# A change to a kernel

A Trainium2 kernel in raw Bass. Each change is traced through the code before it is run; then its result is given, and at the end why.

## The inputs

The reference program's inputs, by name, type and shape:

~~~text
x: float32 [4, 256, 256]
ctx_512: float32 [4, 256, 64]
mask_SxS2_bk1: bool [256, 256]
mask_BxS2_bf0: bool [4, 256]
L0_attn_wq: float32 [256, 2048]
L0_attn_wk: float32 [256, 512]
L0_attn_wv: float32 [256, 512]
L0_attn_wo: float32 [2048, 256]
L0_xattn_Wq: float32 [64, 64]
L0_xattn_bq: float32 [64]
L0_xattn_Wk: float32 [64, 64]
L0_xattn_bk: float32 [64]
L0_ffn_weight: float32 [256, 256]
L0_ffn_scale: float32 [256]
L0_ffn_expert_masks: float32 [32, 256, 256]
L0_ffn_router_w: float32 [32, 256]
~~~

## The kernel

This version passes the check below. Parts that the changes do not touch are left out, as marked.

~~~python
import concourse.bass as bass
from concourse import mybir
from contextlib import ExitStack
B, S, H = 4, 256, 256
NH, NG, D = 16, 4, 128
HG = NH // NG
CHUNK, NCH, TOPK = 32, 8, 4
E_N = 32
CTX = 64
P = 128
KC = H // P
TT = S // P
NT = B * TT
STEPS = NG * 2
SEGS = NT + E_N - 1
SEG_ROWS = (SEGS + 1) // 4
ROW = 264
# ... lines 18 to 21 left out
NCAND = NCH - 1
USES = {0: ["K", "Q", "V0", "V1"], 1: ["Q"], 2: ["K", "Q"], 3: ["Q"],
        4: ["K", "Q"], 5: ["Q"], 6: ["K", "Q"], 7: ["Q"]}
USE0 = {l: sum(len(USES[m]) for m in range(l)) for l in range(9)}
ROPE0 = {l: sum(u in ("K", "Q") for m in range(l) for u in USES[m]) for l in range(9)}
N_USE, N_ROPE, PRE = USE0[8], ROPE0[8], 3
# ... lines 28 to 36 stand in the diff
        def sb(name, shape, dt=fp32):
            return ctx.enter_context(nc.sbuf_tensor(name, shape, dt))
        def pb(name, shape, dt=fp32):
# ... lines 40 to 51 stand in the diff
        xscore = sb("xscore", [P, NT, ROW])
        xnrow = sb("xnrow", [P, TT, H])
        xnT_hi = sb("xnT_hi", [P, KC, S], f32r)
        xnT_lo = sb("xnT_lo", [P, KC, S], f32r)
        qs = sb("qs", [P, 2, 2, 2, S])
        qt, swap = qs[:, 0], qs[:, 1]
        kt = sb("kt", [P, 2, S + NCH])
        values = sb("values", [P, TT, NG * D])
        pp = sb("pp", [P, 4, 384])
        probs, pT = pp[:, 0:2], pp[:, 2:4]
        oT_hi = sb("oT_hi", [P, 2, S], f32r)
        oT_lo = sb("oT_lo", [P, 2, S], f32r)
        tab_sb = sb("tab_sb", [P, 4, S])
        cos_sb, sin_sb, cosq_sb, sinq_sb = (tab_sb[:, i] for i in range(4))
        con_all = sb("con_all", [P, 256 + P])
        con, id_sb = con_all[:, 0:256], con_all[:, 256:256 + P]
        id_bf = sb("id_bf", [P, P], bf16)
        ct_bf = sb("ct_bf", [P, 3, P], bf16)
        cau_bf, tri_bf = ct_bf[:, 0], ct_bf[:, 1:3]
        post = sb("post", [P, TT, H])
        bias_x = sb("bias_x", [P, TT, H], bf16)
        smask_sb = sb("smask_sb", [P, TT, S], u8)
        kmask_sb = sb("kmask_sb", [P, B, S], u8)
        small = sb("small", [P, 512])
        xw_all = sb("xw_all", [CTX, 2 * CTX + 2])
        xw_sb = xw_all[:, 0:2 * CTX].rearrange("p (a n) -> p a n", a=2)
        xb_sb = xw_all[:, 2 * CTX:2 * CTX + 2]
        ffn_sb = sb("ffn_sb", [P, KC * H + KC * E_N])
# ... lines 80 to 99 stand in the diff
        iota_j = con[:, 104:104 + SEGS]
        bound = con[:, 144:151]
        tile_no = con[:, 152:159]
        eps2, neg_half2 = con[:, 176:178], con[:, 178:180]
        token = con[:, 160:168]
        nm = [small[:, 4 * i:4 * i + 4] for i in range(2)]
# ... lines 106 to 122 left out
        lnm, lsum = small[:, 200:202], small[:, 202:204]
# ... lines 124 to 126 left out
        ot = banks[:, 6]
        y_flat = banks[:, 7]
        y = y_flat.rearrange("p (t n) -> p t n", t=TT)
        sums_flat = banks[:, :, :].rearrange("p b n -> p (b n)")[:, 2 * 512 - H:2 * 512 + (NT - 1) * H]
        x0_loaded, cross_loaded, masks_loaded = sem("x0_loaded"), sem("cross_loaded"), sem("masks_loaded")
        weight_loaded = [sem(f"weight_loaded{i}") for i in range(len(SLICES))]
        w_hi_ready, w_lo_ready = sem("w_hi_ready"), sem("w_lo_ready")
        normed_rows_ready, xnT_in_bank, xnT_hi_ready, xnT_lo_ready = sem("normed_rows_ready"), sem("xnT_in_bank"), sem("xnT_hi_ready"), sem("xnT_lo_ready")
        proj_filled, proj_read_by_act, proj_read_by_dve = sem("proj_filled"), sem("proj_read_by_act"), sem("proj_read_by_dve")
        sin_part_ready, rotation_done, chunk_sums_ready = sem("sin_part_ready"), sem("rotation_done"), sem("chunk_sums_ready")
        recips_ready = sem("recips_ready")
        scores_ready, row_min_ready, exp_ready, probs_ready = sem("scores_ready"), sem("row_min_ready"), sem("exp_ready"), sem("probs_ready")
        probsT_in_bank, probsT_ready = sem("probsT_in_bank"), sem("probsT_ready")
        product_in_bank, oT_hi_ready, oT_lo_ready, output_added = sem("product_in_bank"), sem("oT_hi_ready"), sem("oT_lo_ready"), sem("output_added")
        dve_softmax, dve_ternary, dve_norm, dve_post = sem("dve_softmax"), sem("dve_ternary"), sem("dve_norm"), sem("dve_post")
        x1_ready, x1_normed, x2_ready, cross_scored = sem("x1_ready"), sem("x1_normed"), sem("x2_ready"), sem("cross_scored")
        cross_max_ready, cross_exp_ready, x2_normed, x2T_in_bank = sem("cross_max_ready"), sem("cross_exp_ready"), sem("x2_normed"), sem("x2T_in_bank")
# ... lines 144 to 150 stand in the diff
        var_eps_ready, var_eps2_ready = sem("var_eps_ready"), sem("var_eps2_ready")
        stats_ready, rstd_ready, stats2_ready, rstd2_ready = sem("stats_ready"), sem("rstd_ready"), sem("stats2_ready"), sem("rstd2_ready")
# ... lines 153 to 159 stand in the diff
        def bank(l, name):
            return (PRE + USE0[l] + USES[l].index(name)) % 2
        def rope(b, l, name):
            return PRE + N_ROPE * b + ROPE0[l] + (0 if name == "K" or l % 2 else 1)
        def need(eng, s, n):
            if not isinstance(n, int) or n > 0:
# ... lines 166 to 171 left out
        def w(name, part):
            t = w_hi if part == 0 else w_lo
            return t[:, SLICES.index(name), :]
        PARTS = ((0, 0), (0, 1), (1, 0))
        def load_row(engine, table, r):
            return nc.values_load_multi_w_load_instructions(
                seg_i[0:1, table, bass.ds(4 * r, 4)], engines=[engine], min_val=0, max_val=((NT - 1) * H, E_N - 1, (NT - 1) * P)[table],
                skip_runtime_bounds_check_because="a tile is a count of at most NT - 1 edges, and an expert lies below E_N as the last edge does")[1]
        block = ctx.enter_context(nc.Block())
        def read_back(eng, m):
            eng.dma_start(xscore[:, 2 * m:2 * m + 2, :], scratch[2 * m * P:2 * (m + 1) * P].rearrange("(i p) n -> p i n", p=P)).then_inc(back[m], 16)
        @block.sync
        def _(sp):
# ... lines 185 to 188 left out
            def load_w(i):
                sp.dma_start(raw[SLICES[i]], wsrc[SLICES[i]]).then_inc(weight_loaded[i], 16)
            sp.dma_start(rows[:, 0:TT, 0:H], xr[:, 0:TT]).then_inc(x0_loaded, 16)
            load_w(0)
            load_w(1)
            sp.dma_start(tab_sb[:, :, :].rearrange("p a s -> p (a s)"), tables).then_inc(tables_loaded, 16)
            for i in range(2, len(SLICES)):
# ... lines 196 to 211 stand in the diff
        @block.gpsimd
        def _(pool):
            def inverse_std(mv_, rstd_, s_in, n, s_out, s_add):
                pool.wait_ge(s_in, n)
                nc.gpsimd.tensor_tensor(rstd_, mv_[:, :, 1], eps2, ALU.add).then_inc(s_add, 1)
                pool.wait_ge(s_add, n)
                nc.gpsimd.tensor_tensor(rstd_, rstd_, neg_half2, ALU.pow).then_inc(s_out, 1)
            def rotate(i, r, n_, width, dst):
                sw = swap[:, i % 2, 0:width, :]
                pool.wait_ge(proj_read_by_act, n_ + 1)
                nc.gpsimd.tensor_tensor(sw, sw, (sin_sb if width == 1 else sinq_sb)[:, :].unsqueeze(1).to_broadcast([P, width, S]), ALU.mult).then_inc(sin_part_ready, 1)
                pool.wait_ge(proj_read_by_dve, r + 1)
                pool.wait_ge(sin_part_ready, r + 1)
                nc.gpsimd.tensor_tensor(dst, dst, sw, ALU.add).then_inc(rotation_done, 1)
# ... lines 226 to 228 left out
            pool.dma_start(smask_sb[:, :, :], smask.rearrange("(t p) s -> p t s", p=P)).then_inc(key_masks_loaded, 16)
            pool.dma_start(kmask_sb[:, :, :].rearrange("p b s -> p (b s)"),
                           kmask.rearrange("b s -> (b s)").rearrange("(a n) -> a n", a=1).to_broadcast([P, B * S])).then_inc(key_masks_loaded, 16)
            pool.dma_start(ffn_sb[:, :], ffw).then_inc(ffn_loaded, 16)
            pool.dma_start(fs_sb[:, :], ffscale.rearrange("(a n) -> a n", a=1).to_broadcast([P, H])).then_inc(ffn_loaded, 16)
            pool.wait_ge(tables_loaded, 16)
# ... lines 235 to 243 stand in the diff
                                r = rope(b, l, name)
                                i = PRE + ROPE0[l] + (0 if name == "K" or l % 2 else 1)
                                n_ = use(b, l, name)
                                if name == "K":
                                    g = (l // 2 + 1) % NG
                                    rotate(i, r, n_, 1, kt[:, g % 2:g % 2 + 1, 0:S])
                                else:
                                    rotate(i, r, n_, 2, qt[:, l % 2])
                    if l == 0:
                        pool.wait_ge(masks_loaded, 32 * (b + 1))
# ... lines 254 to 260 stand in the diff
                        inverse_std(mv2, rstd2, stats2_ready, 2 * (b - 1) + (1 if l == 1 else 2), rstd2_ready, var_eps2_ready)
                    if not first and l == 2:
                        cross_scores(b - 1)
            def cross_scores(p):
                pool.wait_ge(x1_normed, p + 1)
                if isinstance(p, int) and p == 0:
                    pool.wait_ge(setup_by_act, 8)
                nc.gpsimd.tensor_tensor(post[:, :, :], post[:, :, :], xscore[:, bass.ds(TT * p, TT), 0:S], ALU.mult).then_inc(cross_scored, 1)
                pool.wait_ge(cross_scored, 2 * p + 1)
                pool.wait_ge(mask_bias_ready, 2 * p + 2)
                nc.gpsimd.tensor_tensor(post[:, :, :], post[:, :, :], bias_x[:, :, :], ALU.add).then_inc(cross_scored, 1)
# ... lines 272 to 275 left out
            nc.gpsimd.memset(bias_x[:, :, :], 0.0).then_inc(tl["zeros"], 1)
            for i in range(NT):
                if i == 0:
                    pool.wait_ge(tl["places"], 1)
                nc.gpsimd.indirect_dma_start(scratch, bass.IndirectOffsetOnAxis(slot_u[:, i:i + 1], 0),
                                             rows[:, i, :], None).then_inc(tl["scattered"], 16)
            pool.wait_ge(tl["tokens"], 1)
            for i in range(NT):
                pool.wait_ge(tl["finished"], i + 1)
                nc.gpsimd.indirect_dma_start(out, bass.IndirectOffsetOnAxis(tok_u[:, i:i + 1], 0),
                                             xscore[:, i, 0:H], None).then_inc(tl["written"], 16)
            pool.wait_ge(tl["written"], 16 * NT)
        @block.scalar
        def _(act):
            act.dma_start(con_all[:, :], consts).then_inc(consts_loaded, 16)
            act.dma_start(xw_all[:, :], xw).then_inc(cross_loaded, 16)
            act.dma_start(ctx_sb, ctxT).then_inc(cross_loaded, 16)
            def split_hi(i):
                act.wait_ge(weight_loaded[i], 16)
                nc.scalar.activation(w_hi[:, i, :], raw[SLICES[i]], ACT.Copy).then_inc(w_hi_ready, 1)
            def copy_ot(dst, s_):
                nc.scalar.activation(dst, ot[:, :], ACT.Copy).then_inc(s_, 1)
            def halves(i, r, n_, bk, width):
# ... lines 299 to 301 left out
                nc.scalar.activation(swap[0:64, i % 2, 0:width, :], src[64:128], ACT.Copy)
                nc.scalar.activation(swap[64:128, i % 2, 0:width, :], src[0:64], ACT.Copy).then_inc(proj_read_by_act, 1)
# ... lines 304 to 312 left out
            spare = [sc[:, 2, :], sc[:, 3, :], y[:, :, :].rearrange("p t n -> p (t n)"), ot[:, :]]
            for i in range(4):
                act.wait_ge(setup_by_pe, i + 1)
                nc.scalar.activation(xqk[:, i % 2, (i // 2) * 512:(i // 2 + 1) * 512], spare[i][0:CTX, :], ACT.Identity,
                                     bias=xb_sb[:, i % 2:i % 2 + 1]).then_inc(setup_by_act, 1)
            for i in range(NT // 2):
                act.wait_ge(setup_by_pe, 5 + i)
                nc.scalar.activation(xscore[:, 2 * i:2 * i + 2, 0:S], spare[i].rearrange("p (t n) -> p t n", t=2), ACT.Copy,
                                     scale=CTX ** -0.5).then_inc(setup_by_act, 1)
# ... lines 322 to 324 left out
            def body(b, first, last):
                for l in range(STEPS):
# ... lines 327 to 336 left out
                    if l == 5 and not last:
                        act.wait_ge(xnT_in_bank, b + 2)
                        nc.scalar.activation(xnT_hi[:, :, :].rearrange("p k s -> p (k s)"), proj[:, bank(6, "K"), :], ACT.Copy).then_inc(xnT_hi_ready, 1)
                    if not (first and l == 0):
# ... lines 341 to 343 left out
                        nc.scalar.activation(pT[:, :, :], sc[:, 2 * qq:2 * qq + 2, 0:384], ACT.Copy).then_inc(probsT_ready, 1)
# ... lines 345 to 347 left out
                    for h in range(2):
                        nc.scalar.activation(probs[:, h, 0:P], sc[:, 2 * q + h, 0:P], ACT.Exp, bias=nm[q][:, h:h + 1],
                                             scale=-1.0, accum_out=sums[q][:, h:h + 1])
                        last_i = nc.scalar.activation(probs[:, h, P:384], sc[:, 2 * q + h, P:384], ACT.Exp,
                                                      bias=nm[q][:, 2 + h:3 + h], scale=-1.0, accum_out=sums[q][:, 2 + h:3 + h])
# ... lines 353 to 357 left out
                    if not (first and l == 0) and not (last and l == 7):
                        product_hi()
                    act.wait_ge(recips_ready, v + 1)
                    for h in range(2):
                        nc.scalar.activation(probs[:, h, 0:P], probs[:, h, 0:P], ACT.Copy, scale=rsum[q][:, h:h + 1])
                        last_i = nc.scalar.activation(probs[:, h, P:384], probs[:, h, P:384], ACT.Copy, scale=rsum[q][:, 2 + h:3 + h])
# ... lines 364 to 366 left out
                    if first and l in LATE_HI:
                        split_hi(LATE_HI[l])
                    if l == 0:
                        for i, name in enumerate(("V0", "V1")):
                            act.wait_ge(proj_filled, use(b, 0, name) + 1)
                            nc.scalar.activation(values[:, i, :], proj[:, bank(0, name), :], ACT.Copy).then_inc(proj_read_by_act, 1)
                    if not first and l != 6 and not (last and l == 7):
                        post_act(b - 1, l)
            def post_act(p, l):
# ... lines 376 to 384 left out
                if l == 7:
                    act.wait_ge(expert_ready, p + 1)
                    for t in range(TT):
                        i = nc.scalar.activation(logit[:, t, :], logit[:, t, :], ACT.Exp, bias=lnm[:, t:t + 1],
                                                 accum_out=lsum[:, t:t + 1])
# ... lines 390 to 394 left out
            nc.scalar.activation(pT[:, :, :], sc[:, 2:4, 0:384], ACT.Copy).then_inc(probsT_ready, 1)
# ... lines 396 to 400 left out
                post_act(B - 1, l)
            act.wait_ge(tl["scattered"], 16 * NT)
            for m in range(1, NT // 2, 2):
                read_back(act, m)
            act.wait_ge(tl["expert_columns"], 1)
            nc.scalar.activation(expT[:, 0:4 * P], proj[:, 0], ACT.Copy)
# ... lines 407 to 414 stand in the diff
                return nc.vector.tensor_tensor(out_, a, b_, op)
            def carrier():
                dve.sem_inc(pace, 1)
            class Chain:
                def __init__(self, s, per):
                    self.s, self.per, self.base, self.n = s, per, 0, 0
# ... lines 421 to 432 left out
            def split_lo(i):
                dve.wait_ge(w_hi_ready, i + 1)
                nc.vector.tensor_tensor(w_lo[:, i, :], raw[SLICES[i]], w_hi[:, i, :].bitcast(fp32), ALU.subtract).then_inc(w_lo_ready, 1)
# ... lines 436 to 443 left out
            def row_apply(src, dst, mv_, rstd_, done):
                for t in range(TT):
                    i = nc.vector.tensor_scalar(dst[:, t, :], src[:, t, :], mv_[:, t, 0:1], rstd_[:, t:t + 1], ALU.subtract, ALU.mult)
# ... lines 447 to 449 left out
            def norm_stats(b):
# ... lines 451 to 455 left out
                row_stats(ln, rows[:, bass.ds(TT * b, TT), 0:H], bn, mv, stats_ready)
            def norm_apply(b):
                need(dve, xnT_in_bank, b)
                dve.wait_ge(rstd_ready, b + 1)
                row_apply(rows[:, bass.ds(TT * b, TT), 0:H], xnrow, mv, rstd, normed_rows_ready)
            def xt_lo(bank_):
                return nc.vector.tensor_tensor(xnT_lo[:, :, :].rearrange("p k s -> p (k s)"), bank_,
                                               xnT_hi[:, :, :].rearrange("p k s -> p (k s)").bitcast(fp32), ALU.subtract).then_inc(xnT_lo_ready, 1)
            def times_cos(n_, bk, width, dst):
                dve.wait_ge(proj_read_by_act, n_ + 1)
                tt(dst, proj[:, bk, 0:width * S].rearrange("p (h s) -> p h s", h=width),
                   (cos_sb if width == 1 else cosq_sb)[:, :].unsqueeze(1).to_broadcast([P, width, S]), ALU.mult).then_inc(proj_read_by_dve, 1)
            def chunk_sums(g, r):
                dve.wait_ge(rotation_done, r + 1)
                nc.vector.tensor_reduce(kt[:, g % 2, S:S + NCH], kt[:, g % 2, 0:S].rearrange("p (n c) -> p n c", c=CHUNK),
                                        AX.X, ALU.add).then_inc(chunk_sums_ready, 1)
# ... lines 472 to 481 left out
            xt_lo(ot[:, :])
# ... lines 483 to 493 left out
            def ternary():
                dve.wait_ge(ffn_loaded, 32)
                nc.vector.tensor_scalar(tern_flat, tern_flat, 2.0, 1.0, ALU.mult, ALU.min).then_inc(dve_ternary, 1)
                dve.wait_ge(dve_ternary, 1)
                nc.vector.tensor_scalar(tern_flat, tern_flat, -1.0, 12582912.0, ALU.max, ALU.add).then_inc(dve_ternary, 1)
# ... lines 499 to 505 stand in the diff
                q = l % 2
                s2 = sc[:, 2 * q:2 * q + 2, :]
                sm.at(v * SM_N)
                dve.wait_ge(scores_ready, v + 1)
                sm.count(tt(gate[:, :, 0:NCAND], cand.unsqueeze(1).to_broadcast([P, 2, NCAND]), s2[:, :, 384:384 + NCAND], ALU.subtract))
# ... lines 511 to 519 left out
                sm(nc.vector.scalar_tensor_tensor(selb[:, :, 0:NCAND], mark[:, :, 0:NCAND], PICKED, ncand.unsqueeze(1).to_broadcast([P, 2, NCAND]),
                                                  ALU.is_lt, ALU.mult), carry=True)
                for h in range(2):
                    view = s2[:, h, P:384].rearrange("p (n c) -> p n c", c=CHUNK)
                    i = nc.vector.tensor_tensor_reduce(out=view, in0=view, in1=selb[:, h].unsqueeze(2).to_broadcast([P, NCH, CHUNK]),
                                                       scale=1.0, scalar=3.0e38, op0=ALU.add, op1=ALU.min, accum_out=nm[q][:, 2 + h:3 + h])
# ... lines 526 to 529 left out
            def ot_lo(v1):
                dve.wait_ge(oT_hi_ready, v1 + 1)
                tt(oT_lo[:, :, :].rearrange("p k s -> p (k s)"), ot[:, :], oT_hi[:, :, :].rearrange("p k s -> p (k s)").bitcast(fp32),
                   ALU.subtract).then_inc(oT_lo_ready, 1)
            def body(b, first, last):
                for l in range(STEPS):
# ... lines 536 to 545 left out
                    if not first and l == 7:
# ... lines 547 to 552 left out
                    if not (first and l == 0):
# ... lines 554 to 556 left out
                    if first and l == 0:
                        ternary()
                    if first and l in LATE_LO:
                        split_lo(LATE_LO[l])
                    if l == 4 and not last:
                        norm_apply(b + 1)
                    if not first:
                        post_dve(b - 1, l)
                    if l == 3 and not last:
                        norm_stats(b + 1)
            POST_N = 7
# ... lines 568 to 573 stand in the diff
                nc.vector.tensor_copy(logit, ot[:, 0:TT * E_N].rearrange("p (t e) -> p t e", t=TT)).then_inc(logits_read, 1)
            def post_dve(p, l):
                base = p * POST_N
                r2 = rows[:, bass.ds(TT * p, TT), 0:H]
                if l == 1:
                    dve.wait_ge(output_added, STEPS * (p + 1))
                    tt(r2, r2, y[:, :, :], ALU.add).then_inc(x1_ready, 1)
# ... lines 581 to 583 left out
                if l == 0:
                    if isinstance(p, int) and p == 0 or not isinstance(p, int):
                        dve.wait_ge(key_masks_loaded, 32)
                    tt(bias_x[:, :, :], smask_sb[:, :, :], kmask_sb[:, bass.ds(p, 1), :].to_broadcast([P, TT, S]), ALU.max).then_inc(mask_bias_ready, 1)
                    dve.wait_ge(mask_bias_ready, 2 * p + 1)
                    nc.vector.tensor_scalar(bias_x[:, :, :], bias_x[:, :, :], NEG, None, ALU.mult).then_inc(mask_bias_ready, 1)
                if l == 2:
                    dve.wait_ge(rstd2_ready, 2 * p + 1)
                    row_apply(r2, post, mv2, rstd2, x1_normed)
                    if isinstance(p, int) and p == B - 1:
                        dve.wait_ge(x1_normed, B)
                        tt(post[:, :, :], post[:, :, :], xscore[:, TT * p:TT * (p + 1), 0:S], ALU.mult).then_inc(cross_scored, 1)
                        dve.wait_ge(cross_scored, 2 * p + 1)
                        for t in range(TT):
                            i = nc.vector.tensor_tensor_reduce(out=post[:, t, :], in0=post[:, t, :], in1=bias_x[:, t, :], scale=1.0,
                                                               scalar=2 * NEG, op0=ALU.add, op1=ALU.max, accum_out=xmx[:, t:t + 1])
                        i.then_inc(cross_scored, 1)
                if l == 3:
# ... lines 602 to 607 left out
                    nc.vector.tensor_scalar(xnm, xmx, -1.0, None, ALU.mult).then_inc(cross_max_ready, 1)
                if l == 4:
# ... lines 610 to 612 left out
                    pc(tt(xsum, xsum, xany, ALU.mult))
                    pc(nc.vector.reciprocal(xrs, xsum))
                    pc(tt(xrs, xrs, xany, ALU.mult))
                    for t in range(TT):
                        i = nc.vector.scalar_tensor_tensor(rows[:, bass.ds(TT * p + t, 1), 0:H].rearrange("p a n -> p (a n)"), post[:, t, :], xrs[:, t:t + 1],
                                                           rows[:, bass.ds(TT * p + t, 1), 0:H].rearrange("p a n -> p (a n)"), ALU.mult, ALU.add)
# ... lines 619 to 624 left out
                if l == 7:
# ... lines 626 to 633 left out
                    nc.vector.tensor_scalar(lnm, lg8x[:, :, 0], -1.0, None, ALU.mult)
                    dve.wait_ge(top_indexed, 2 * p + 2)
                    nc.vector.tensor_scalar(rows[:, bass.ds(TT * p, TT), 256:257].rearrange("p t a -> p (t a)"), idxx[:, :, 0],
                                            float(E_N - 1), None, ALU.min).then_inc(expert_ready, 1)
                    nc.vector.tensor_copy(rows[:, bass.ds(TT * p, TT), 259:260].rearrange("p t a -> p (t a)"), mv2[:, :, 0])
                    nc.vector.tensor_copy(rows[:, bass.ds(TT * p, TT), 260:261].rearrange("p t a -> p (t a)"), rstd2)
# ... lines 640 to 648 left out
            nc.vector.memset(seg_i[:, :, 0:1], 0).then_inc(tl["tables"], 1)
# ... lines 650 to 655 left out
            oh3 = oh.rearrange("p (e i) -> p i e", i=NT)
            tt(oh3, rows[:, :, 256].unsqueeze(2).to_broadcast([P, NT, E_N]), iota_e.unsqueeze(1).to_broadcast([P, NT, E_N]),
               ALU.is_equal).then_inc(tl["onehot"], 1)
# ... lines 659 to 663 left out
            run3 = run.rearrange("p (e i) -> p e i", e=E_N)
            tc(nc.vector.tensor_tensor_scan(run, cnt, zero256, 0.0, ALU.add, ALU.add))
            dve.wait_ge(tl["counts"], 2)
            wk1 = probs[:, 0, 0:256]
            tc(tt(wk1, proj[:, 0, 0:256], run, ALU.add))
            tc(tt(wk1, wk1, oh, ALU.mult))
            place = small[:, 0:NT]
            tc(nc.vector.tensor_reduce(place, wk1.rearrange("p (e i) -> p i e", i=NT), AX.X, ALU.add))
            nc.vector.tensor_copy(slot_u[:, :], place).then_inc(tl["places"], 1)
            q_c = swap[:, 0, 0, :].rearrange("p (i e) -> p i e", i=NT)
            incl = run3[:, :, NT - 1]
            tc(tt(q_c, incl.unsqueeze(1).to_broadcast([P, NT, E_N]), token.unsqueeze(2).to_broadcast([P, NT, E_N]), ALU.is_le))
            nc.vector.tensor_reduce(exp_q, q_c, AX.X, ALU.add).then_inc(tl["row_experts"], 1)
            edge_c = probs[:, 1, 0:7 * E_N].rearrange("p (i e) -> p i e", i=NT - 1)
            tc(tt(edge_c, incl.unsqueeze(1).to_broadcast([P, NT - 1, E_N]), bound.unsqueeze(2).to_broadcast([P, NT - 1, E_N]), ALU.is_lt))
            edge = small[:, 16:23]
            tc(nc.vector.tensor_reduce(edge, edge_c, AX.X, ALU.add))
            tc(tt(edge, edge, tile_no, ALU.add))
            seg_c = post[:, :, :].rearrange("p a b -> p (a b)")[:, 0:SEGS * (NT - 1)].rearrange("p (j i) -> p j i", i=NT - 1)
            tc(tt(seg_c, edge.unsqueeze(1).to_broadcast([P, SEGS, NT - 1]), iota_j.unsqueeze(2).to_broadcast([P, SEGS, NT - 1]), ALU.is_le))
            tile_f = small[:, 32:32 + SEGS]
            tc(nc.vector.tensor_reduce(tile_f, seg_c, AX.X, ALU.add))
            exp_f = small[:, 80:80 + SEGS]
            tc(tt(exp_f, iota_j, tile_f, ALU.subtract))
            nc.vector.tensor_scalar(seg_i[:, 0, 1:1 + SEGS], tile_f, float(H), None, ALU.mult)
            nc.vector.tensor_scalar(seg_i[:, 2, 1:1 + SEGS], tile_f, float(P), None, ALU.mult)
            nc.vector.tensor_copy(seg_i[:, 1, 1:1 + SEGS], exp_f).then_inc(tl["tables"], 1)
            def normalise(i):
                dve.wait_ge(back[i // 2], 16)
                if i > 3:
# ... lines 694 to 723 stand in the diff
                stage(r, False)
            stage(SEG_ROWS - 1, False, lambda k: finish(0, 0) if k == 0 else finish(1, 2) if k == 1 else None)
            finish(3, 4)
            finish(5, 6)
            finish(7, 7)
        @block.tensor
        def _(pe):
            mm = nc.tensor.matmul
            spare = [sc[:, 2, :], sc[:, 3, :], y[:, :, :].rearrange("p t n -> p (t n)"), ot[:, :]]
            def transposes(src, bank_):
                for t in range(TT):
                    for kc in range(KC):
                        i = nc.tensor.transpose(bank_[:, kc * S + t * P:kc * S + (t + 1) * P], src[:, t, kc * P:(kc + 1) * P], id_sb[:, :])
# ... lines 737 to 739 left out
            transposes(xnrow, ot).then_inc(xnT_in_bank, 1)
            def cross_attention():
                pe.wait_ge(cross_loaded, 32)
                for i in (0, 1, 2, 3):
                    if i == 3:
                        pe.wait_ge(xnT_lo_ready, 1)
                    mm(spare[i][0:CTX, :], xw_sb[:, i % 2, :], ctx_sb[:, (i // 2) * 512:(i // 2 + 1) * 512],
                       start=True, stop=True).then_inc(setup_by_pe, 1)
                for i in range(NT):
# ... lines 749 to 751 left out
                    xs = mm(spare[i // 2][:, (i % 2) * S:(i % 2 + 1) * S], xqk[:, 0, bb * S + t * P:bb * S + (t + 1) * P],
                            xqk[:, 1, bb * S:(bb + 1) * S], start=True, stop=True)
                    if i % 2:
                        xs.then_inc(setup_by_pe, 1)
# ... lines 756 to 762 left out
            def project(name, b, l, n_, bk, g):
                need(pe, proj_read_by_act, n_ - 1)
                need(pe, proj_read_by_dve, dve_seen(n_, b, l, name))
                if name == "K":
                    for n, (a, c) in enumerate(PARTS):
                        for kc in range(KC):
                            i = mm(proj[:, bk, 0:S], w("K", a)[:, kc * 512 + g * D:kc * 512 + (g + 1) * D],
                                   (xnT_hi if c == 0 else xnT_lo)[:, kc, :], start=(n + kc == 0), stop=(n == 2 and kc == KC - 1))
                elif name == "Q":
                    for h in range(2):
                        hh = 2 * (l % 2) + h
                        for n, (a, c) in enumerate(PARTS):
                            for kc in range(KC):
                                i = mm(proj[:, bk, h * S:(h + 1) * S], w(f"Q{g}", a)[:, kc * 512 + hh * D:kc * 512 + (hh + 1) * D],
                                       (xnT_hi if c == 0 else xnT_lo)[:, kc, :], start=(n + kc == 0), stop=(n == 2 and kc == KC - 1))
                else:
                    t = int(name[1])
                    for n, (a, c) in enumerate(PARTS):
                        for kc in range(KC):
                            i = mm(proj[:, bk, :], (xnT_hi if c == 0 else xnT_lo)[:, kc, t * P:(t + 1) * P],
                                   w("V", a)[:, kc * 512:(kc + 1) * 512], start=(n + kc == 0), stop=(n == 2 and kc == KC - 1))
                i.then_inc(proj_filled, 1)
            def scores(v, l):
                q, g = l % 2, l // 2
                need(pe, probsT_ready, v - 1)
                for h in range(2):
                    bk = sc[:, 2 * q + h, :]
                    mm(bk[:, 0:P], qt[:, q, h, 0:P], kt[:, g % 2, 0:P], start=True, stop=False)
                    mm(bk[:, 0:P], id_bf[:, :], cau_bf[:, :], start=False, stop=True)
                    mm(bk[:, P:P + S + NCH], qt[:, q, h, P:S], kt[:, g % 2, :], start=True, stop=False)
# ... lines 793 to 818 left out
            pe.wait_ge(w_lo_ready, 1)
            pe.wait_ge(xnT_lo_ready, 1)
            project("K", 0, 0, 0, 0, 0)
            pe.wait_ge(w_lo_ready, 2)
# ... lines 823 to 825 left out
            def body(b, first, last):
                for l in range(STEPS):
                    v = b * STEPS + l
                    def projections():
                        if last and l >= 6:
                            return
                        for name in USES[l]:
# ... lines 833 to 835 left out
                            if first:
                                pe.wait_ge(w_lo_ready, SLICES.index(f"Q{g}") + 1)
# ... lines 838 to 857 left out
                    if not first and l == 7:
# ... lines 859 to 864 left out
                    if not (first and l == 0) and not (last and l == 7):
                        transpose_probs(v - 1, (l - 1) % 2)
                    if not (first and l < 2):
                        if first and l % 2 == 0:
                            pe.wait_ge(w_lo_ready, SLICES.index(f"O{(l - 2) // 2}") + 1)
# ... lines 870 to 872 left out
                    if not (first and l == 0):
                        if not first and l == 7:
# ... lines 875 to 878 left out
                    if first and l == 7:
                        pe.wait_ge(w_lo_ready, len(SLICES))
                    if l == 0:
                        if first:
                            pe.wait_ge(w_lo_ready, 3)
                        for name in ("V0", "V1"):
                            project(name, b, 0, use(b, 0, name), bank(0, name), 0)
            def post_pe(p, l, v):
                if l == 6:
# ... lines 888 to 890 left out
                    transposes(post, ot).then_inc(x2T_in_bank, 1)
                if l == 7:
# ... lines 893 to 895 left out
                    for t in range(TT):
                        for kc in range(KC):
                            i = mm(ot[:, t * E_N:(t + 1) * E_N], post[:, kc, t * P:(t + 1) * P], rw_sb[:, kc, :], start=(kc == 0), stop=(kc == KC - 1))
# ... lines 899 to 909 left out
            mm(proj[:, 1, 0:256], tri_bf[:, 1], oh, start=True, stop=True).then_inc(tl["counts"], 1)
            mm(proj[:, 0, 0:256], tri_bf[:, 0], oh, start=True, stop=True).then_inc(tl["counts"], 1)
            pe.wait_ge(tl["row_experts"], 1)
            pe.wait_ge(tl["places"], 1)
            for i in range(NT):
                e_ = mm((proj[:, 0], y_flat)[i // 4][:, (i % 4) * P:(i % 4 + 1) * P], exp_q[:, i:i + 1].to_broadcast([P, P]), id_sb[:, :], start=True, stop=True)
            e_.then_inc(tl["expert_columns"], 1)
            pe.wait_ge(tl["zeros"], 1)
            pe.wait_ge(tl["scattered"], 16 * NT)
            for m in (1, 2, 3, 4, 5, 1, 2, 3):
                mm(banks[:, m, :], id_bf[:, :], bias_x[:, :, :].rearrange("p t s -> p (t s)"), start=True, stop=False, skip_group_check=True)
            def transpose_sorted(m):
                pe.wait_ge(tl["normed"], 2 * m + 2)
                need(pe, tl["sortedT"], m - 1)
                if m == 1:
# ... lines 925 to 931 stand in the diff
                cols = load_row(mybir.EngineType.PE, 0, r)
                exs = load_row(mybir.EngineType.PE, 1, r)
# ... lines 934 to 942 stand in the diff
            transpose_sorted(0)
            transpose_sorted(1)
            pe.wait_ge(tl["tables"], 2)
            pe.wait_ge(experts_ready, E_N)
            multiply(0, True, lambda k: transpose_sorted(k + 1))
            with pe.Fori(1, SEG_ROWS) as r:
                multiply(r, False)
def kernel(x, ctx_512, mask_SxS2_bk1, mask_BxS2_bf0, L0_attn_wq, L0_attn_wk, L0_attn_wv, L0_attn_wo, L0_xattn_Wq,
# ... lines 951 to 956 left out
    inv = (1.0 / np.float32(10000.0) ** (np.arange(0, D, 2, dtype=np.float32) / np.float32(D))).astype(np.float32)
    ang = (np.arange(S, dtype=np.float32)[:, None] * inv[None, :]).astype(np.float32)
    cos, sin = np.cos(ang).astype(np.float32).T, np.sin(ang).astype(np.float32).T
    p_, f_ = np.arange(P)[:, None], np.arange(P)[None, :]
    con = np.zeros((P, 256), np.float32)
# ... lines 962 to 964 left out
    con[:, 72:104] = np.arange(E_N)
    con[:, 104:104 + SEGS] = np.arange(SEGS)
    con[:, 144:151] = P * np.arange(1, NT)
    con[:, 152:159] = np.arange(1, NT)
    con[:, 176:178], con[:, 178:180] = EPS, -0.5
    con[:, 160:168] = P * np.arange(NT)[None, :] + p_
    def by_slices(a, cols):
        return lay(a.reshape(KC, P, -1, cols).transpose(1, 2, 0, 3).reshape(P, -1))
    c2, s2 = np.concatenate([cos, cos], 0), np.concatenate([-sin, sin], 0)
    arrays = {
        "x": lay(x),
        "ctxT": lay(ctx_512.reshape(B * S, CTX).T),
# ... lines 977 to 981 left out
        "wo": lay(L0_attn_wo.reshape(NH, D, H).transpose(1, 0, 2).reshape(D, NH * H)),
        "xw": lay(np.concatenate([L0_xattn_Wq.T, L0_xattn_Wk.T, L0_xattn_bq[:, None], L0_xattn_bk[:, None]], 1)),
        "ffw": lay(np.concatenate([by_slices(L0_ffn_weight.T, H), by_slices(L0_ffn_router_w.T, E_N)], 1)),
        "ffscale": lay(L0_ffn_scale),
        "masks": lay(L0_ffn_expert_masks.reshape(E_N, H, KC, P).transpose(3, 0, 2, 1).reshape(P, E_N * KC * H)),
        "tables": lay(np.concatenate([c2, s2, c2 * np.float32(-SCALE), s2 * np.float32(-SCALE)], 1)),
        "consts": lay(np.concatenate([con, np.eye(P, dtype=np.float32)], 1)),
        "causal": lay(np.concatenate([np.where(f_ <= p_, 0.0, -NEG), (p_ < f_) - 1.0, np.ones((P, P))], 1).astype(np.float32)),
# ... lines 990 to 995 left out
    out = nc.dram_tensor("out_0_dram", (B * S, H), mybir.dt.float32, kind="ExternalOutput").ap()
    scratch = nc.dram_tensor("scratch_rows", (B * S, ROW), mybir.dt.float32, kind="Internal").ap()
    program(nc, *args, out, scratch)
    r = run_bass_kernel_spmd(nc, [feeds], core_ids=[0])
    return r.results[0]["out_0_dram"].reshape(B, S, H)
~~~

## The check

Each version is built for the chip and then run in the instruction-level simulator with its race detector on. The run must end, and the outputs must be finite and agree with the reference within bounds. A version can fail by a data race, a semaphore race, a deadlock, NaN or inf, wrong values, a read of memory that it has not written, or a refusal by the build. The simulator fills memory that was never written with NaN and refuses most reads of bytes that still belong to an earlier tile.

## Change 1, to the kernel above

~~~diff
--- before.py
+++ after.py
@@ -28,9 +28,9 @@
 SLICES = ["K", "Q0", "V", "Q1", "O0", "Q2", "Q3", "O1", "O2", "O3"]
 LATE_HI = {0: 6, 1: 7, 2: 8, 3: 9}
 LATE_LO = {0: 5, 1: 6, 2: 7, 3: 8, 4: 9}
-RAW_E = 12
+XN_UNIT = 2048.0
 def program(nc, x, ctxT, smask, kmask, wq, wk, wv, wo, xw, ffw, ffscale, masks, tables, consts, causal, out, scratch):
-    fp32, f32r, bf16 = mybir.dt.float32, mybir.dt.float32r, mybir.dt.bfloat16
+    fp32, f32r, bf16, fp16 = mybir.dt.float32, mybir.dt.float32r, mybir.dt.bfloat16, mybir.dt.float16
     u32, i32, u8 = mybir.dt.uint32, mybir.dt.int32, mybir.dt.uint8
     ALU, ACT, AX = mybir.AluOpType, mybir.ActivationFunctionType, mybir.AxisListType
     with ExitStack() as ctx:
@@ -40,12 +40,13 @@
             return ctx.enter_context(nc.psum_tensor(name, shape, dt))
         def sem(name):
             return ctx.enter_context(nc.semaphore(name))
-        experts = sb("experts", [P, E_N, KC, H])
+        experts = sb("experts", [P, E_N, KC, H], fp16)
         exp_flat = experts[:, :, :, :].rearrange("p e k o -> p (e k o)")
-        raw0 = RAW_E * KC * H
+        spill = sb("spill", [P, 2048])
+        setup_in = sb("setup_in", [CTX, 3072])
         raw = {}
         for i, name in enumerate(SLICES):
-            raw[name] = exp_flat[:, raw0 + i * 1024:raw0 + (i + 1) * 1024]
+            raw[name] = exp_flat[:, i * 2048:(i + 1) * 2048].bitcast(fp32) if i < 8 else spill[:, (i - 8) * 1024:(i - 7) * 1024]
         w_hi = sb("w_hi", [P, len(SLICES), 1024], f32r)
         w_lo = sb("w_lo", [P, len(SLICES), 1024], f32r)
         rows = sb("rows", [P, NT, ROW])
@@ -80,20 +81,23 @@
         tern = ffn_sb[:, 0:KC * H].rearrange("p (k o) -> p k o", k=KC)
         rw_sb = ffn_sb[:, KC * H:KC * (H + E_N)].rearrange("p (k e) -> p k e", k=KC)
         tern_flat = tern[:, :, :].rearrange("p k o -> p (k o)")
+        tern_h = sb("tern_h", [P, KC * H], fp16)
         fs_sb = sb("fs_sb", [P, H])
-        ctx_sb = experts[0:CTX, 6:8, :, :].rearrange("p e k o -> p (e k o)")
+        ctx_sb = setup_in[:, 0:1024]
         slot_u = sb("slot_u", [P, NT], u32)
         tok_u = sb("tok_u", [P, NT], u32)
         seg_i = sb("seg_i", [P, 3, 4 * SEG_ROWS], i32)
         ct_f = probs[:, 0, :]
         lg8x = sb("lg8x", [P, TT, 8])
         idxx = sb("idxx", [P, TT, 8], u32)
-        xqk = experts[0:CTX, 8:12, :, :].rearrange("p e k o -> p (e k o)").rearrange("p (a n) -> p a n", a=2)
+        xqk = setup_in[:, 1024:3072].rearrange("p (a n) -> p a n", a=2)
         oh = xnrow[:, 0, 0:NT * E_N // 2].bitcast(bf16)
         zero256 = cos_sb
-        sortedT = qs[:, :, :, :, :].rearrange("p a b c s -> p a (b c s)")
-        expT = values[:, :, :].rearrange("p t n -> p (t n)")
-        stage_x = pp[:, :, :].rearrange("p a n -> p (a n)")[:, 0:4 * H].rearrange("p (s k n) -> p s k n", s=4, k=KC)
+        sortedT = qs[:, :, :, :, :].rearrange("p a b c s -> p (a b c s)").bitcast(fp16).rearrange("p (x k n) -> p x k n", x=2, k=KC)
+        expT = values[:, :, :].rearrange("p t n -> p (t n)").bitcast(fp16)[:, 0:NT * P]
+        stage_x = pp[:, :, :].rearrange("p a n -> p (a n)")[:, 0:4 * H].bitcast(fp16).rearrange("p (s x k n) -> p s x k n", s=4, x=2, k=KC)
+        stage_m = pp[:, :, :].rearrange("p a n -> p (a n)")[:, 4 * H:4 * H + 2 * P].bitcast(fp16).rearrange("p (s n) -> p s n", s=4)
+        weighted = spill[:, :].rearrange("p (i n) -> p i n", i=NT)
         cand = con[:, 0:7]
         ncand = con[:, 8:15]
         iota_e = con[:, 72:104]
@@ -144,7 +148,7 @@
         x2T_ready = sem("x2T_ready")
         top_found, top_indexed = sem("top_found"), sem("top_indexed")
         logits_in_bank, logits_read, expert_ready, logit_exp_ready = sem("logits_in_bank"), sem("logits_read"), sem("expert_ready"), sem("logit_exp_ready")
-        row_facts_ready = sem("row_facts_ready")
+        row_facts_ready, unit_ready = sem("row_facts_ready"), sem("unit_ready")
         x_rest_loaded, consts_loaded, tables_loaded, ffn_loaded = sem("x_rest_loaded"), sem("consts_loaded"), sem("tables_loaded"), sem("ffn_loaded")
         causal_loaded = sem("causal_loaded")
         mask_bias_ready, pace = sem("mask_bias_ready"), sem("pace")
@@ -153,7 +157,7 @@
         key_masks_loaded, experts_ready = sem("key_masks_loaded"), sem("experts_ready")
         setup_by_pe, setup_by_act, setup_by_dve = sem("setup_by_pe"), sem("setup_by_act"), sem("setup_by_dve")
         tl = {n: sem("tl_" + n) for n in ("onehot", "counts", "chain", "places", "scattered", "tokens", "row_experts", "normed", "transposed",
-                                          "sortedT", "expert_columns", "expT", "zeros", "tables", "segment", "staged", "finished", "written")}
+                                          "sortedT", "expert_columns", "expT", "zeros", "tables", "segment", "masked", "staged", "sortedT_hi", "scaled", "finished", "written")}
         back = [sem(f"tl_back{m}") for m in range(NT // 2)]
         def use(b, l, name):
             return PRE + N_USE * b + USE0[l] + USES[l].index(name)
@@ -196,16 +200,6 @@
                 load_w(i)
                 if i == 3:
                     sp.dma_start(rows[:, TT:NT, 0:H], xr[:, TT:NT]).then_inc(x_rest_loaded, 16)
-            for i in range(8):
-                if 4 * i == RAW_E:
-                    sp.wait_ge(w_lo_ready, len(SLICES))
-                    sp.wait_ge(w_hi_ready, len(SLICES))
-                if i == 1:
-                    sp.wait_ge(setup_by_pe, 8)
-                if i % 2 == 0 and i > 0:
-                    sp.wait_ge(masks_loaded, 16 * i)
-                sp.dma_start(experts[:, 4 * i:4 * i + 4].rearrange("p e k o -> p (e k o)"),
-                             masks[:, 4 * i * KC * H:4 * (i + 1) * KC * H]).then_inc(masks_loaded, 16)
             sp.wait_ge(tl["scattered"], 16 * NT)
             for m in range(0, NT // 2, 2):
                 read_back(sp, m)
@@ -235,9 +229,17 @@
             rotate(0, 0, 0, 1, kt[:, 0:1, 0:S])
             rotate(1, 1, 1, 2, qt[:, 0])
             rotate(2, 2, 2, 2, qt[:, 1])
+            def load_masks(i):
+                pool.wait_ge(w_lo_ready, i + 1)
+                pool.dma_start(experts[:, 4 * i:4 * i + 4].rearrange("p e k o -> p (e k o)"),
+                               masks[:, 4 * i * KC * H:4 * (i + 1) * KC * H]).then_inc(masks_loaded, 16)
+            load_masks(0)
+            load_masks(1)
             def body(b, first, last):
                 for l in range(STEPS):
                     v = b * STEPS + l
+                    if first and l >= 2:
+                        load_masks(l)
                     if not (last and l >= 6):
                         for name in USES[l]:
                             if name in ("K", "Q"):
@@ -254,7 +256,7 @@
                     if first and l == 0:
                         pool.wait_ge(dve_ternary, 4)
                     e_ap = experts[:, bass.ds(b * STEPS + l, 1), :, :].rearrange("p a k o -> p (a k o)")
-                    nc.gpsimd.tensor_tensor(e_ap, e_ap, tern_flat, ALU.mult).then_inc(experts_ready, 1)
+                    nc.gpsimd.tensor_tensor(e_ap, e_ap, tern_h[:, :], ALU.mult).then_inc(experts_ready, 1)
                     if l == 3 and not last:
                         inverse_std(mv, rstd, stats_ready, b + 2, rstd_ready, var_eps_ready)
                     if not first and l in (1, 4):
@@ -407,8 +409,9 @@
             nc.scalar.activation(expT[:, 4 * P:NT * P], y_flat, ACT.Copy).then_inc(tl["expT"], 1)
             for m in range(NT // 2):
                 act.wait_ge(tl["transposed"], m + 1)
-                nc.scalar.activation(sortedT[:, :, 2 * m * P:2 * (m + 1) * P].rearrange("p k (i s) -> p i k s", i=2),
-                                     (ot[:, :] if m % 2 == 0 else y_flat).rearrange("p (i k s) -> p i k s", i=2, k=KC), ACT.Copy).then_inc(tl["sortedT"], 1)
+                nc.scalar.activation(sortedT[:, 0, :, 2 * m * P:2 * (m + 1) * P],
+                                     (ot[:, :] if m % 2 == 0 else y_flat).rearrange("p (k s) -> p k s", k=KC), ACT.Copy,
+                                     scale=XN_UNIT).then_inc(tl["sortedT_hi"], 1)
         @block.vector
         def _(dve):
             def tt(out_, a, b_, op):
@@ -499,7 +502,7 @@
                 dve.wait_ge(dve_ternary, 2)
                 nc.vector.tensor_scalar(tern_flat, tern_flat, 12582912.0, None, ALU.subtract).then_inc(dve_ternary, 1)
                 dve.wait_ge(dve_ternary, 3)
-                tt(tern[:, :, :], tern[:, :, :], fs_sb[:, :].unsqueeze(1).to_broadcast([P, KC, H]), ALU.mult).then_inc(dve_ternary, 1)
+                nc.vector.tensor_copy(tern_h[:, :], tern_flat).then_inc(dve_ternary, 1)
             SM_N = 5
             sm = Chain(dve_softmax, SM_N)
             def softmax_max(v, l):
@@ -568,6 +571,8 @@
             pc = Chain(dve_post, POST_N)
             def top_weight(p):
                 dve.wait_ge(logit_exp_ready, p + 1)
+                nc.vector.tensor_scalar(lsum, lsum, XN_UNIT, None, ALU.mult).then_inc(unit_ready, 1)
+                dve.wait_ge(unit_ready, p + 1)
                 nc.vector.reciprocal(rows[:, bass.ds(TT * p, TT), 257:258].rearrange("p t a -> p (t a)"), lsum).then_inc(row_facts_ready, 1)
             def take_logits(p):
                 dve.wait_ge(logits_in_bank, p + 1)
@@ -694,30 +699,54 @@
                     dve.wait_ge(tl["transposed"], i // 2 - 1)
                 nc.vector.tensor_scalar((xnrow, post)[(i // 2) % 2][:, i % 2, :], xscore[:, i, 0:H], xscore[:, i, 259:260], xscore[:, i, 260:261],
                                         ALU.subtract, ALU.mult).then_inc(tl["normed"], 1)
+            def sorted_lo(m):
+                dve.wait_ge(tl["sortedT_hi"], m + 1)
+                nc.vector.scalar_tensor_tensor(sortedT[:, 1, :, 2 * m * P:2 * (m + 1) * P],
+                                               (ot[:, :] if m % 2 == 0 else y_flat).rearrange("p (k s) -> p k s", k=KC), XN_UNIT,
+                                               sortedT[:, 0, :, 2 * m * P:2 * (m + 1) * P],
+                                               ALU.mult, ALU.subtract).then_inc(tl["sortedT"], 1)
             def stage(r, first, between=None):
                 cols = load_row(mybir.EngineType.DVE, 2, r)
-                for k in range(1 if first else 0, 4):
+                begin = 1 if first else 0
+                def mask(k):
                     j = 4 * r + k - 1
+                    nc.vector.tensor_scalar(stage_m[:, k], expT[:, bass.ds(cols[k], P)], exp_f[:, bass.ds(j, 1)], None,
+                                            ALU.is_equal).then_inc(tl["masked"], 1)
+                if first:
+                    dve.wait_ge(tl["expT"], 1)
+                mask(begin)
+                for k in range(begin, 4):
+                    j = 4 * r + k - 1
+                    if k < 3:
+                        mask(k + 1)
                     if isinstance(j, int) and j < NT:
                         dve.wait_ge(tl["sortedT"], j // 2 + 1)
-                        dve.wait_ge(tl["expT"], 1)
                     need(dve, tl["segment"], j - 3)
-                    nc.vector.scalar_tensor_tensor(stage_x[:, k], expT[:, bass.ds(cols[k], P)].unsqueeze(1).to_broadcast([P, KC, P]), exp_f[:, bass.ds(j, 1)],
-                                                   sortedT[:, :, bass.ds(cols[k], P)], ALU.is_equal, ALU.mult).then_inc(tl["staged"], 1)
+                    dve.wait_ge(tl["masked"], j + 1)
+                    tt(stage_x[:, k].rearrange("p x k n -> p (x k) n"), sortedT[:, :, :, bass.ds(cols[k], P)].rearrange("p x k n -> p (x k) n"),
+                       stage_m[:, k].unsqueeze(1).to_broadcast([P, 2 * KC, P]), ALU.mult).then_inc(tl["staged"], 1)
                     if between and k < 3:
                         between(k)
             def finish(first_tile, last_tile):
                 dve.wait_ge(tl["segment"], E_N + last_tile)
                 for i in range(first_tile, last_tile + 1):
-                    nc.vector.scalar_tensor_tensor(xscore[:, i, 0:H], sums_flat[:, i * H:(i + 1) * H], xscore[:, i, 257:258],
-                                                   xscore[:, i, 0:H], ALU.mult, ALU.add).then_inc(tl["finished"], 1)
+                    nc.vector.scalar_tensor_tensor(weighted[:, i, :], sums_flat[:, i * H:(i + 1) * H], xscore[:, i, 257:258],
+                                                   fs_sb[:, :], ALU.mult, ALU.mult).then_inc(tl["scaled"], 1)
+                for i in range(first_tile, last_tile + 1):
+                    dve.wait_ge(tl["scaled"], i + 1)
+                    tt(xscore[:, i, 0:H], weighted[:, i, :], xscore[:, i, 0:H], ALU.add).then_inc(tl["finished"], 1)
             def normalise_pair(m):
                 normalise(2 * m)
                 normalise(2 * m + 1)
             normalise_pair(0)
             normalise_pair(1)
+            sorted_lo(0)
             dve.wait_ge(tl["tables"], 2)
-            stage(0, True, lambda k: normalise_pair(k + 1))
+            def next_pair(k):
+                normalise_pair(k + 1)
+                sorted_lo(k)
+            stage(0, True, next_pair)
+            sorted_lo(3)
             stage(1, False)
             nc.vector.tensor_copy(tok_u[:, :], xscore[:, :, 258]).then_inc(tl["tokens"], 1)
             with dve.Fori(2, SEG_ROWS - 1) as r:
@@ -925,7 +954,7 @@
                     pe.wait_ge(tl["expT"], 1)
                 for i in (2 * m, 2 * m + 1):
                     for kc in range(KC):
-                        t_ = nc.tensor.transpose((ot[:, :] if m % 2 == 0 else y_flat)[:, ((i % 2) * KC + kc) * P:((i % 2) * KC + kc + 1) * P],
+                        t_ = nc.tensor.transpose((ot[:, :] if m % 2 == 0 else y_flat)[:, (kc * 2 + i % 2) * P:(kc * 2 + i % 2 + 1) * P],
                                                  (xnrow, post)[m % 2][:, i % 2, kc * P:(kc + 1) * P], id_sb[:, :])
                 t_.then_inc(tl["transposed"], 1)
             def multiply(r, first, between=None):
@@ -934,9 +963,10 @@
                 for k in range(1 if first else 0, 4):
                     j = 4 * r + k - 1
                     pe.wait_ge(tl["staged"], j + 1)
-                    for kc in range(KC):
-                        i = mm(sums_flat[:, bass.ds(cols[k], H)], stage_x[:, k, kc, :],
-                               experts[:, bass.ds(exs[k], 1), kc, :].rearrange("p a n -> p (a n)"), start=False, stop=False, skip_group_check=True)
+                    for part in range(2):
+                        for kc in range(KC):
+                            i = mm(sums_flat[:, bass.ds(cols[k], H)], stage_x[:, k, part, kc, :],
+                                   experts[:, bass.ds(exs[k], 1), kc, :].rearrange("p a n -> p (a n)"), start=False, stop=False, skip_group_check=True)
                     i.then_inc(tl["segment"], 1)
                     if between and k < 3:
                         between(k)
~~~

### Trace

1. Hunks in order.
- `RAW_E` goes, `XN_UNIT` comes, and `fp16` is added.
- `experts` becomes fp16; `spill` and `setup_in` are new; `raw` moves onto the whole of `experts` and onto `spill`.
- `tern_h` is new. `ctx_sb` and `xqk` move to `setup_in`. `sortedT`, `expT`, `stage_x` and `stage_m` become fp16 views; `weighted` views `spill`.
- New semaphores are `unit_ready`, `masked`, `sortedT_hi` and `scaled`.
- The eight mask loads leave sync and become `load_masks` on gpsimd.
- The expert product uses `tern_h`.
- ACT writes the high half of `sortedT` and DVE the low half (`sorted_lo`).
- The ternary end, `top_weight`, `stage` and `finish` change; the transposes change column order; `multiply` gains a `part` loop.

2. Space. `experts` was 32*512*4 = 65536 bytes per partition and is now 32768. Added are `spill` 8192, `setup_in` 12288 and `tern_h` 1024. The sum shrinks, so there is no space refusal.

3. Does a mask load overwrite weights still being split? `raw[i]` for i < 8 is fp16 elements i*2048 to (i+1)*2048. `experts[:, 4*i:4*i+4]` is 4*512 = 2048 elements at the same offset. `load_masks(i)` waits for `w_lo_ready` i+1, and `split_lo(i)` itself waits `w_hi_ready` i+1 before reading `raw`. Both readers are done; `pool.wait_ge(w_lo_ready, i + 1)` closes it. Slices 8 and 9 live in `spill`, which masks never touch.

4. Can those waits deadlock? The pool loads slice l at step l of the first body. `LATE_LO` splits slice 5 at DVE step 0, 6 at step 1 and 7 at step 2. Pool step 7 needs `w_lo_ready` 8, reached at DVE step 2; pool step 5 needs 6, reached at step 0. Earlier slices belong to setup lines left out, which the PE waits for as well. No cycle shows.

5. Is the DMA legal? `masks` goes into an fp16 tile, a cast if the DRAM array is fp32. The Trainium skill's DMA page ties casts to GpSimd issue, and `pool.dma_start` is that.

6. What became of the counts on `masks_loaded`? The old sync loop held `sp.wait_ge(masks_loaded, 16 * i)` before loads 2, 4 and 6, so at most one pair was in flight at each threshold of 32, 64, 96. Those lines are deleted. Now loads 0 and 1 are issued before the body. At b = 0, l = 0 the pool waits `masks_loaded >= 32`, and only these two can feed it, so that wait is sound.

7. Next, l = 2 to 7 of the first body issue loads 2, 3, 4, 5, 6, 7, each `.then_inc(masks_loaded, 16)` on the one semaphore. Between them stand only `w_lo_ready` waits and waits for projections. None of the printed lines waits on `masks_loaded` until b = 1, l = 0, which asks for 64. Six loads can be in flight, able to lift the count from 32 to 128. The 32 steps needed can come from engines finishing loads 4 and 5 while loads 2 or 3 still lack some. Then the product reads `experts` 8 on the strength of other loads' increments.

8. Might issue on one gpsimd queue order them? The DMA page says nothing orders DMAs across the 16 engines, and warns precisely that two DMAs in flight sharing a semaphore can let the wait pass early. Program order on the pool therefore does not save the wait at 64, nor the one at 96. Only 128 at b = 3 is a total. Could the `w_lo_ready` waits separate them? They follow weight splits, not mask arrivals. This remains open and is a semaphore race.

9. Setup inputs: `setup_in` is 3072 wide; `ctx_sb` takes 1024 and `xqk` 2048. Both are written by the act DMA and by activations before use. The removed `setup_by_pe` wait guarded the old overlap, which no longer exists.

10. Views in the tail. `sortedT` is 2048 fp32 = 4096 fp16 = 2*2*1024. `stage_x` takes 1024 fp32 = 2048 fp16 = 4*2*2*128; `stage_m` takes 256 fp32 = 512 fp16 = 4*128, ending at 1280 of 1536. `q_c` overlaps the low half of `sortedT`, but `sorted_lo` follows `sortedT_hi`, which follows the PE's transposes, and those follow `tl["row_experts"]`. Ordered.

11. Tail handshake. `sorted_lo(0)` needs `sortedT_hi` 1, from ACT after `transposed` 1, after `normed` 2. In `stage(0)`, k = 1 waits `sortedT` 1, stages j = 0, then runs `normalise_pair(2)` and `sorted_lo(1)`; PE transposed pair 1 before `multiply`. At k = 2, `sorted_lo(2)` needs transpose 2, done by PE after segment 0, with `staged` 1 and `sortedT` 1 already met. At k = 3, j = 2 needs `sortedT` 2, given by `sorted_lo(1)`. `sorted_lo(3)` needs transpose 3 after segment 1, with `sortedT` 2 met. `stage(1)` needs 2, 3, 3, 4. No deadlock.

12. `masked`: the first trip makes 1, 2, 3; r = 1 makes 4 to 7; in the loop mask(0) makes 4r. The wait `j + 1` matches each. Rewriting a `stage_m` slot follows its reader on the same engine, and the waits on `masked` between them cover that reader.

13. Values. LayerNorm rows are at most about 16, so 16*2048 = 32768 fits fp16. `lsum` is scaled by 2048 before the reciprocal, with `unit_ready` between, which cancels the factor. `fs_sb` is applied per output column in `finish`, replacing its product in `tern`. The transposes put kc outermost, matching `(k s)`. fp16 operands with PSUM fp32 sums are legal, and banks 1 to 5 are zeroed first as before.

14. Weighing. Arithmetic, views and the tail handshake hold. The one open fault is `masks_loaded`: thresholds 64 and 96 against six unpaced loads. A detector that asks which increments can meet a wait should report it at b = 1. The forecast is a semaphore race; the doubt is whether the checker treats one gpsimd queue as ordered.

Verdict before the run: it fails with a semaphore race (chance of passing: 27 in 100).

### Result

The version failed with a semaphore race.

~~~text
SemaphoreRace: Pool (I-4690) waits for semaphore $102 masks_loaded >= 64, which can be met by Pool (I-120) (incremented it to 48), Pool (I-133) (incremented it to 64) and also by Pool (I-166) (incremented it to 112), Pool (I-179) (incremented it to 128): on hardware the wait may pass after either.
~~~

## Trying a fix

Steps 7 and 8 found this. The wait for `masks_loaded` >= 64 counts the increments to 48 and 64, yet loads 6 and 7 (112 and 128) are in flight too. Each pair must be issued after the previous pair's full count, which also covers the wait for 96.

~~~diff
--- before.py
+++ after.py
@@ -232,4 +232,6 @@
             def load_masks(i):
                 pool.wait_ge(w_lo_ready, i + 1)
+                if i % 2 == 0 and i > 0:
+                    pool.wait_ge(masks_loaded, 16 * i)
                 pool.dma_start(experts[:, 4 * i:4 * i + 4].rearrange("p e k o -> p (e k o)"),
                                masks[:, 4 * i * KC * H:4 * (i + 1) * KC * H]).then_inc(masks_loaded, 16)
~~~

Loads 2, 4 and 6 now wait for 32, 64 and 96, each the sum of every load issued so far. Later increments are therefore ordered after those that the waits at 64 and 96 count. The new waits depend only on loads already issued, so they add no cycle, and no buffer grows. The remaining risk is a second fault in the fp16 tail, in its numbers or its left-out lines, that the first report hid; the trace of the tail makes that less likely. Chance of passing: 83 in 100.

The patched version passed the check.

The pass confirms that pairing the loads removes the reported race; the patched version was not run on a chip. It cures the fault. The wait for 32 before load 2 adds no order, since the pool already waits for 32 at `l == 0`. Given up is the overlap of later pairs, and the pool itself now holds its later work at loads 4 and 6 until the masks arrive.

## Why change 1 failed

The deciding rule is in the Trainium skill's DMA page: DMAs in flight on one semaphore can fill a count early, and nothing orders the 16 engines. Before the change, `sp.wait_ge(masks_loaded, 16 * i)` in the sync loop protected these loads. By that page a chip could read masks that have not landed; not run.

The trace in hindsight. One step is false in a detail: step 7 says that only `w_lo_ready` waits and waits for projections stand between the loads, but `inverse_std` at `l == 3` also waits on `stats_ready` and `var_eps_ready`. Those waits follow row statistics and not mask arrivals, so the conclusion stands. Steps 6 to 8 decided it. Step 7 illustrated with loads 4 and 5, while the message prints the increments of loads 6 and 7; both sets can feed the wait. The result settles the doubt left in step 14: the checker does not take issue on one gpsimd queue as enough to order these completions. Step 4 leaned on left-out setup lines for the early weight splits; the patched version, which keeps those waits and passes, shows no deadlock there. The trace named no second fault, and the run of the patched version reported none.

To carry over. When a change moves DMA loads that share one semaphore, or deletes waits between them, list the deleted waits. Then check for each wait below the total that every increment it does not count is ordered after the wait, or after the increments that it counts. A later load may be in flight at the wait when the second holds, as loads 6 and 7 may be at the wait for 64 at b = 1 in the patched version.
